# A change to a kernel

A Trainium2 kernel in raw Bass for eight cores. Each change is traced through the code before it is run; then its result is given, and at the end why.

## The inputs

From the reference program:

~~~python
kernel_name = 'mk_flamingo_gated_d4_seqx_r8_32a6c6'
~~~

The reference program's inputs, by name, type and shape, before any split over the cores:

~~~text
x: float32 [16, 64, 512]
ctx_4096: float32 [16, 64, 512]
pos_BxS2: int32 [16, 64]
mask_BxSxS2_ik0: int32 [16, 64, 64]
g_xattn: float32 [4]
g_ffn: float32 [4]
L0_xattn_Wq: float32 [512, 4096]
L0_xattn_Wk: float32 [512, 512]
L0_xattn_Wv: float32 [512, 512]
L0_xattn_Wo: float32 [4096, 512]
L0_ffn_w_gate: float32 [256, 512]
L0_ffn_s_wgate: float32 [256]
L0_ffn_w_up: float32 [256, 512]
L0_ffn_s_wup: float32 [256]
L0_ffn_w_down: float32 [512, 256]
L0_ffn_s_wdown: float32 [512]
L0_ffn_inv_gate: float32 [512]
L0_ffn_inv_up: float32 [512]
L0_ffn_inv_inter: float32 [256]
L1_xattn_Wq: float32 [512, 4096]
L1_xattn_Wk: float32 [512, 1024]
L1_xattn_Wv: float32 [512, 1024]
L1_xattn_Wo: float32 [4096, 512]
L1_ffn_W_org: float32 [512, 512]
L1_ffn_lora_down: float32 [8, 512, 64]
L1_ffn_lora_up: float32 [8, 64, 512]
L1_ffn_lora_keys: float32 [8, 128]
L1_ffn_Wq: float32 [128, 512]
L2_xattn_Wq: float32 [1536, 512]
L2_xattn_Wk: float32 [384, 512]
L2_xattn_Wv: float32 [384, 512]
L2_xattn_Wo: float32 [512, 1536]
L2_ffn_W_base: float32 [512, 512]
L2_ffn_b_base: float32 [512]
L2_ffn_W_router: float32 [8, 512]
L2_ffn_A: float32 [8, 16, 512]
L2_ffn_B: float32 [8, 512, 16]
L3_ffn_w_gate_up: float32 [2752, 512]
L3_ffn_w_down: float32 [512, 1376]
~~~

## The kernel

This version passes the check below. Parts that the changes do not touch are left out, as marked.

~~~python
from contextlib import ExitStack
import numpy as np
import concourse.bass as bass
from concourse import mybir
CORES = 8
P = 128
B, S, D = 16, 64, 512
BC = B // CORES
KC = D // P
G = 4
BANK = 512
MASKED = -1.0e9
# ... lines 13 to 25 left out
POSITIONS = 512
HD = (128, 128, 96)
# ... lines 28 to 31 left out
RAW_SLOTS, SPLIT_SLOTS = 7, 4
F32, F32R, BF16 = mybir.dt.float32, mybir.dt.float32r, mybir.dt.bfloat16
I32, U32 = mybir.dt.int32, mybir.dt.uint32
# ... lines 35 to 41 stand in the diff
    return min(GATE3, I3 - m * GATE3)
def chunk_rows(c):
    return min(P, I3 - c * P)
def signals(step):
    kind = step[0]
    if kind == "WARM":
        return {}
    if kind == "DARK":
        return dict(dve=["dark"])
    if kind == "GLOW":
        return dict(pe=["lit"])
    if kind == "HI":
        return dict(act=["hi"])
    if kind == "LO":
        return dict(dve=["lo"])
    if kind == "LN":
        root = ["half", "guess", "a", "y", "t", "q", "r"]
# ... lines 59 to 66 stand in the diff
        return dict(pe=["table"], dve=["table"])
    if kind == "HOT":
        return dict(dve=["pos", "neg", "wrap", "clip", "hot"])
    if kind == "MASK":
        return dict(dve=["ones"])
    if kind == "BLANK":
        return dict(pool=["blank"])
    if kind == "KEYS":
        return dict(pe=["made"]) if step[1] == 1 else dict(pe=["made"], act=["out"])
    if kind == "KROPE":
        return dict(dve=["cosed", "sined"], pool=["out"])
    if kind == "KTURN":
        return dict(pe=["turned"], act=["out"])
    if kind == "VALUES":
        return dict(pe=["made"], act=["out"])
    if kind == "QUERIES":
        return dict(pe=["made"]) if step[1] == 1 else dict(pe=["made"], act=["out"])
    if kind == "QROPE":
        return dict(dve=["cosed", "sined"], pool=["out"])
    if kind == "QTURN":
        return dict(pe=["turned"], act=["out"]) if step[1] == 1 else dict(pe=["turned"], dve=["out"])
    if kind == "FILL":
        return dict(pool=["filled"])
# ... lines 90 to 92 left out
        return dict(pe=["made"], dve=["max", "bias"], act=["exp"])
    if kind == "SCALE":
        return dict(dve=["inv"], pool=["p"])
    if kind == "PTURN":
        return dict(pe=["turned"], act=["out"])
    if kind == "PV":
        return dict(pe=["made"], act=["hi"], dve=["lo"])
    if kind == "WO":
        return dict(pe=["made"])
    if kind in ("OUT", "ADD1", "ADD3"):
        return dict(dve=["x"])
    if kind == "QUANT0":
        return dict(pool=["product1"], dve=["product0"] + [w + c for w in ("amax", "scale", "inverse", "scaled", "rounded", "q")
                                                           for c in "01"])
    if kind == "QTURN0":
        return dict(pe=["turned"], act=["out"])
    if kind == "GATE0":
        return dict(pe=["made"], act=["tanh"], dve=["gate", "up", "silu", "gated", "clipped"])
    if kind == "QUANT0I":
        return dict(dve=["product", "amax", "scale", "inverse", "scaled", "rounded", "q"])
    if kind == "DOWN0":
        return dict(pe=["made"], dve=["scaled", "x"])
    if kind in ("LORA1", "BASE1", "BASE1LO", "UP1", "BASE2", "BASE2LO"):
        return dict(pe=["made"])
    if kind in ("MEAN1", "ROUTE1"):
        return dict(pe=["made"], dve=["out"])
    if kind == "SCORE1":
        return dict(pe=["made"], act=["exp"], dve=["max", "bias", "inv", "coef"])
    if kind == "COEF1":
        return dict(dve=["out"])
    if kind == "HTURN1":
        return dict(pe=["turned"], act=["hi"], dve=["lo"])
    if kind == "ROUTE2":
        return dict(pe=["made"], dve=["top", "where", "index", "gap", "den", "w1", "w2", "o1", "o2", "w", "hw"], act=["exp"])
    if kind == "BIAS2":
        return dict(pool=["gated", "x"])
    if kind == "HTURN2":
        return dict(pe=["turned"], act=["hi"], dve=["lo"])
    if kind == "ADD2":
        return dict(pe=["made"], dve=["x"])
    if kind == "CONTEXT3":
        return dict(pe=["k", "kswap", "v0", "v1"], act=["v0", "v1"])
    if kind == "FORWARD3":
        return dict(pe=["q"], act=["q"], dve=["same", "swap"])
    if kind == "INVERSE3":
        return dict(pe=["corr"], act=["corr"])
    if kind == "LAGS3":
        return dict(dve=["top", "shift", "rest", "weights", "sum", "inv", "w"], act=["exp"])
    if kind == "WTURN3":
        return dict(pe=["turned"], act=["out"])
    if kind == "MIX3":
        return dict(pe=["w0", "s0", "w1", "s1"], dve=["w0", "s0", "w1", "s1"])
    if kind == "RESULT3":
        return dict(pe=["made"], dve=["x"])
    if kind == "GATE3":
        return dict(pe=["made"], act=["tanh"], dve=["gated", "h"])
    if kind == "HTURN3":
        return dict(pe=["turned"], act=["hi"], dve=["lo"])
    if kind == "DOWN3":
        return dict(pe=["made"])
    raise ValueError(kind)
def banks(step):
    kind = step[0]
    me = lambda bank, who, event: {bank: (who, step, event)}
    if kind in ("WARM", "GLOW"):
# ... lines 158 to 163 left out
        bank = "q%d" % (step[2] % 2)
# ... lines 165 to 170 left out
        bank = "q%d" % (step[2] % 2)
# ... lines 172 to 226 left out
def tiles_of(step):
    kind = step[0]
    if kind == "KEYS":
        _, lay, h = step
        return [(("k", lay, h if lay == 1 else 0), KC * G * HD[lay])]
    if kind == "VALUES":
        _, lay, h = step
# ... lines 234 to 244 left out
    if kind in ("BASE1", "BASE1LO"):
# ... lines 246 to 250 left out
    if kind in ("BASE2", "BASE2LO"):
        return [(("base2",), KC * D)]
    if kind == "ADD2":
        return [(("up2",), D)]
    if kind == "GATE3":
        return [(("gate3", step[1]), KC * 2 * gate_columns(step[1]))]
# ... lines 257 to 266 stand in the diff
        """lo q w lo hi s lo hi o n t lo v hi hi lo lo""")
TAIL = ("""QUERIES:0:7 ROPE PTURN:0:5 hi SCORES:0:6 lo WO:0:4 SCALE:0:6 QTURN:0:7 lo hi PV:0:5 lo lo hi
    PTURN:0:6 hi SCORES:0:7 lo WO:0:5 SCALE:0:7 lo hi PV:0:6 lo lo hi KEYS:1:0 PTURN:0:7 hi lo WO:0:6 lo
    hi PV:0:7 lo lo hi hi lo hi VALUES:1:0 WO:0:7 lo hi hi""",
        """FILL:1:7 PTURN:1:5 hi SCORES:1:6 QTURN:1:7 lo hi WO:1:4 SCALE:1:6 PV:1:5 hi hi lo lo PTURN:1:6 hi
    SCORES:1:7 lo hi WO:1:5 SCALE:1:7 lo PV:1:6 hi hi lo lo PTURN:1:7 hi lo hi WO:1:6 lo hi PV:1:7 hi lo
    lo lo hi hi WO:1:7 lo hi hi""",
# ... lines 274 to 280 stand in the diff
FEED1 = """OUT:1 WARM:v:8:3 LN:f1 lo TURN:f1 MEAN1 LORA1 hi ROUTE1 SCORE1 BASE1 COEF1 lo lo hi HTURN1 BASE1LO
    UP1 lo lo hi hi lo ADD1 WARM:v:14:4 LN:a2 TURN:a2 hi hi lo lo"""
FEED2 = """OUT:2 LN:f2 CONTEXT3 TURN:f2 BIAS2 ROUTE2 BASE2 hi HTURN2 BASE2LO hi lo ADD2 WARM:v:14:5"""
MIX = """LN:a3 hi lo FORWARD3 WARM:v:4:6 hi hi hi lo lo INVERSE3 WARM:v:28:7 LAGS3 lo WTURN3 hi hi lo lo MIX3
    RESULT3 WARM:v:8:8"""
FEED3 = """hi hi lo lo LN:f3 hi hi lo lo TURN:f3 GATE3:0 hi hi lo lo GATE3:1 hi hi lo lo GATE3:2 HTURN3:0 hi lo
    lo GATE3:3 HTURN3:1 hi hi hi lo lo GATE3:4 HTURN3:2 hi hi lo lo GATE3:5 HTURN3:3 hi hi hi lo lo
# ... lines 288 to 294 stand in the diff
    n, ahead = GROUPS[lay], AHEAD[lay]
    beside = BESIDE.split()
    of_group = {"q": ("QUERIES", ahead), "t": ("QTURN", 1), "s": ("SCORES", 0), "n": ("SCALE", 0), "r": ("QROPE", ahead), "f": ("FILL", 1),
                "w": ("PTURN", -1), "v": ("PV", -1), "o": ("WO", -2)}
    steps = words(HEAD[lay])
# ... lines 300 to 310 left out
def plan():
    main = words(START)
    for lay, feed in enumerate((FEED0, FEED1, FEED2)):
# ... lines 314 to 316 left out
    for step in main:
# ... lines 318 to 322 left out
    his = [("HI", i, h) for i in range(len(tiles)) for h in range(2)]
    los = [("LO", i, h) for i in range(len(tiles)) for h in range(2)]
    def split(queue, before=None):
        while queue and (before is None or queue[0][1] <= before):
            kind, i, h = queue[0]
            free = i < SPLIT_SLOTS or last_use[tiles[i - SPLIT_SLOTS][0]] in used
            if kind == "HI" and not free or kind == "LO" and ("HI", i, h) not in used:
# ... lines 330 to 335 left out
    for step in main:
# ... lines 337 to 340 left out
        else:
            for tile in tiles_of(step):
                split(his, tiles.index(tile))
                split(los, tiles.index(tile))
            steps.append(step)
# ... lines 346 to 352 stand in the diff
    steps, tiles, last_use = plan()
    tile_at = {name: i for i, (name, _) in enumerate(tiles)}
    number, events = dict.fromkeys(ENGINES, 0), {}
    for step in steps:
# ... lines 357 to 361 left out
    for step in steps:
        for bank, reader in banks(step).items():
            bank_before[step, bank] = taken.get(bank)
            if reader is not None:
                taken[bank] = reader
    def at(who, step, event):
        return events[who, step, event]
    with ExitStack() as ctx:
        def sb(name, cols, dt=F32, stack=ctx):
            return stack.enter_context(nc.sbuf_tensor(name, [P, cols], dt))
        def sem(name):
            return ctx.enter_context(nc.semaphore(name))
        done = {e: sem(e + "_done") for e in ENGINES}
        pe_done, act_done, dve_done, pool_done = (done[e] for e in ENGINES)
        loaded = {name: sem("loaded_" + name) for name, *_ in INPUTS}
        tile_in = [sem("tile_in%d" % i) for i in range(RAW_SLOTS)]
# ... lines 378 to 385 stand in the diff
        raw = [sb("raw%d" % i, TILE) for i in range(RAW_SLOTS)]
        split = [sb("split%d" % i, 2 * TILE, F32R) for i in range(SPLIT_SLOTS)]
        qn = [sb("qn%d" % i, G * P) for i in range(2)]
        turned = [sb("rotary%d" % i, G * P) for i in range(2)]
        rope, pos, hot = sb("rope_sb", POSITIONS // P * 2 * P), sb("pos_sb", 3 * P), sb("hot", POSITIONS)
        cossin = sb("cossin", 2 * P)
        mraw, valid = sb("mask_sb", BC * S, I32), sb("valid", BC * S, I32)
        route1, bias2 = sb("route1_sb", KC * ROUTER + EXPERTS + P), sb("bias2_sb", D + 16)
        shared = ExitStack()
        inv0 = sb("inv0", 3 * D + 3 * I0, F32, shared)
        shared.close()
        four = sb("four", 14 * P)
        sb("place_of_inv0", 3 * D + 3 * I0 - 14 * P, F32)
        attn = ExitStack()
        KT, V = sb("KT", 8 * P, F32, attn), sb("V", 8 * P, F32, attn)
        inner = ExitStack()
        QT = [sb("QT%d" % i, BC * G * S, F32, inner) for i in range(2)]
        prob = [sb("prob%d" % i, BC * (G // 2 * P + S), F32, inner) for i in range(2)]
        PT = sb("PT", G * P, F32, inner)
# ... lines 405 to 410 left out
        gu0, th0, in0, y0 = sb("gu0", 2 * I0, F32, ff0), sb("th0", I0, F32, ff0), sb("in0", I0, F32, ff0), sb("y0", D, F32, ff0)
        sc0 = sb("sc0", 16, F32, ff0)
        ff0.close()
        ff1 = ExitStack()
        mean1, same1 = sb("mean1", KC * P, F32, ff1), sb("same1", P, F32, ff1)
        q1, rt1 = sb("q1", P, F32, ff1), sb("rt1", 32, F32, ff1)
        h1, hT1 = sb("h1", D, F32, ff1), sb("hT1", 2 * D, F32R, ff1)
# ... lines 418 to 420 left out
        va3 = [sb("va3_%d" % i, D, F32, l3) for i in range(2)]
        ff2 = ExitStack()
        h2, hT2, rt2, ix2 = sb("h2", P, F32, ff2), sb("hT2", 2 * P, F32R, ff2), sb("rt2", 64, F32, ff2), sb("ix2", 8, U32, ff2)
        ff2.close()
        qa3, pr3, co3, ex3 = sb("qa3", D, F32, l3), sb("pr3", 6 * D, F32, l3), sb("co3", D, F32, l3), sb("ex3", D, F32, l3)
        w3, wT3, top3, sm3 = sb("w3", D, F32, l3), sb("wT3", D, F32, l3), sb("top3", 64, F32, l3), sb("sm3", 16, F32, l3)
        l3.close()
        th3, t3 = sb("th3", GATE3), sb("t3", GATE3)
        h3 = [sb("h3_%d" % i, GATE3) for i in range(2)]
# ... lines 430 to 446 stand in the diff
            for step in steps:
                if step[0] in handlers:
                    handlers[step[0]](step)
        def counter(me):
            count = [0]
            def one(step, event):
                count[0] += 1
                assert events[me, step, event] == count[0], (me, step, event)
                return 1
            return one
        block = ctx.enter_context(nc.Block())
        @block.sync
        def _(sp):
            waiting = list(INPUTS)
            offset = 0
            for i in range(len(tiles) + 1):
                while waiting and (waiting[0][3] <= i or i == len(tiles)):
# ... lines 464 to 466 left out
                    sp.dma_start(loads[name], dram[name]).then_inc(loaded[name], 16)
# ... lines 468 to 487 left out
        def _(pe):
# ... lines 489 to 496 left out
            def tile_halves(name):
                i = tile_at[name]
                pe.wait_ge(act_done, at("act", ("HI", i, 0), "hi"))
                return splitv[i % SPLIT_SLOTS], at("act", ("HI", i, 1), "hi"), [at("dve", ("LO", i, h), "lo") for h in range(2)]
            def tile_hi(name):
                i = tile_at[name]
                pe.wait_ge(act_done, at("act", ("HI", i, 1), "hi"))
                return splitv[i % SPLIT_SLOTS], at("dve", ("LO", i, 1), "lo")
            def three(out, lhs, rhs, first=True, last=True, lhs_hi=None, lhs_lo=None, rhs_lo=None, part=slice(3), rhs_hi=None, rhs_lo_first=None):
# ... lines 506 to 508 left out
                for a, b, lo in passes[part]:
# ... lines 510 to 513 left out
                    for i in range(len(lhs)):
# ... lines 515 to 520 left out
                        mm = pe.matmul(out, lhs[i][a], rhs[i][b], start=first and i == a == b == 0,
                                       stop=last and i == len(lhs) - 1 and (a, b) == passes[2][:2])
                return mm
            def transposed(tag):
# ... lines 525 to 531 stand in the diff
                for i in range(n):
                    pe.matmul(bank[name][:, 0:P], ident[:, :], ident[:, :], start=True, stop=True)
            def glow(step):
                _, name, n = step
                pe.wait_ge(dve_done, at("dve", ("DARK",), "dark"))
                for i in range(n):
                    mm = pe.matmul(bank[name][:, 0:P], hot[:, 0:P], hot[:, 0:P], start=True, stop=True)
                mm.then_inc(pe_done, one(step, "lit"))
            def turn(step):
# ... lines 541 to 554 stand in the diff
                pe.wait_ge(loaded["rope"], 16)
                pe.wait_ge(dve_done, at("dve", ("HOT",), "hot"))
                n = POSITIONS // P
                for c in range(n):
                    mm = pe.matmul(bank["t"][:, 0:2 * P], hot[:, c * P:(c + 1) * P], rope[:, c * 2 * P:(c + 1) * 2 * P],
# ... lines 560 to 569 stand in the diff
                w, w_lo = tile_hi(tiles_of(step)[0][0])
                o = "q%d" % (h % 2)
                bank_free(step, o)
                n, hd = G * HD[lay], HD[lay]
                if lay == 1:
                    three(bank[o][:, :], [[ctxTv[:, a, k, :] for a in range(2)] for k in range(KC)],
                          [[w[:, a, k * n:(k + 1) * n] for a in range(2)] for k in range(KC)], rhs_lo=w_lo).then_inc(pe_done, one(step, "made"))
                    return
                for i in range(2):
                    c = (2 * h + i) * hd
                    mm = three(bank[o][0:hd, i * 2 * P:(i + 1) * 2 * P], [[w[:, a, k * n + c:k * n + c + hd] for a in range(2)] for k in range(KC)],
                               [[both_of[:, a, k, :] for a in range(2)] for k in range(KC)], lhs_lo=w_lo)
                mm.then_inc(pe_done, one(step, "made"))
            def keys_turn(step):
                h = step[1]
                pe.wait_ge(pool_done, at("pool", ("KROPE", h), "out"))
                bank_free(step, "t")
                for c in range(G):
                    mm = pe.transpose(bank["t"][:, c * P:(c + 1) * P], qn[h][:, c * P:(c + 1) * P], ident[:, :])
# ... lines 589 to 599 stand in the diff
                _, lay, g = step
                latents_in = transposed(("a", lay))
                if lay == g == 0:
# ... lines 603 to 606 left out
                o, n = "q%d" % (g % 2), G * HD[lay]
# ... lines 608 to 610 left out
            def queries_turn(step):
# ... lines 612 to 614 left out
                else:
                    pe.wait_ge(act_done, at("act", ("QUERIES", lay, g), "out"))
                bank_free(step, "t")
                hd = HD[lay]
                for c in range(G):
                    mm = pe.transpose(bank["t"][0:hd, c * P:(c + 1) * P], qn[g % 2][:, c * hd:(c + 1) * hd], ident[:, :])
                mm.then_inc(pe_done, one(step, "turned"))
            def scores(step):
                _, lay, g = step
                who = "act" if lay == 1 else "dve"
                pe.wait_ge(done[who], at(who, ("QTURN", lay, g), "out"))
                if g == 0:
                    pe.wait_ge(act_done, at("act", ("KTURN", 1) if lay == 1 else ("KEYS", lay, 1), "out"))
                o, hd, kv = "s%d" % (g % 2), HD[lay], kv_of(lay, g)
# ... lines 629 to 638 stand in the diff
                _, lay, g = step
                pe.wait_ge(pool_done, at("pool", ("SCALE", lay, g), "p"))
                bank_free(step, "p")
                for t in range(G):
                    mm = pe.transpose(bank["p"][:, t * P:(t + 1) * P], prob[g % 2][:, t * P:(t + 1) * P], ident[:, :])
                mm.then_inc(pe_done, one(step, "turned"))
            def probs_values(step):
                _, lay, g = step
                pe.wait_ge(act_done, at("act", ("PTURN", lay, g), "out"))
                if g == 0:
                    pe.wait_ge(act_done, at("act", ("VALUES", lay, 1), "out"))
                bank_free(step, "v")
                hd, kv, n = HD[lay], kv_of(lay, g), G * S
                for b in range(BC):
                    v0 = kv * P if lay == 1 else b * G * hd + kv * hd
                    mm = pe.matmul(bank["v"][0:hd, b * n:(b + 1) * n], V[:, v0:v0 + hd], PT[:, b * n:(b + 1) * n],
                                   start=True, stop=True)
                mm.then_inc(pe_done, one(step, "made"))
            def output(step):
# ... lines 658 to 662 left out
                hd = HD[lay]
# ... lines 664 to 666 left out
            def quants_turn(step):
# ... lines 668 to 671 left out
                for k in range(KC if c < 2 else I0 // P):
                    mm = pe.transpose(bank[o][:, k * P:(k + 1) * P], q0[:, c * D + k * P:c * D + (k + 1) * P], ident[:, :])
                mm.then_inc(pe_done, one(step, "turned"))
            def quantized(out, c, w, w_lo, n, k0, width):
                for a in range(2):
                    if a == 1:
                        pe.wait_ge(dve_done, w_lo)
                    for k in range(n):
                        mm = pe.matmul(out, qT0[:, c * D + k * P:c * D + (k + 1) * P], w[:, a, k * D + k0:k * D + k0 + width],
                                       start=k == 0 and a == 0, stop=k == n - 1 and a == 1)
                return mm
            def gate0(step):
# ... lines 684 to 687 left out
                for c in range(2):
                    mm = quantized(bank["v"][:, c * I0:(c + 1) * I0], c, w, w_lo, KC, c * I0, I0)
                mm.then_inc(pe_done, one(step, "made"))
# ... lines 691 to 714 left out
            def mean1_(step):
                pe.wait_ge(loaded["route1"], 16)
                pe.wait_ge(dve_done, at("dve", ("LN", ("f", 1)), "same"))
                bank_free(step, "s0")
                for k in range(KC):
                    mm = pe.matmul(bank["s0"][:, k * P:(k + 1) * P], zn[:, k * P:(k + 1) * P], same1[:, :], start=True, stop=True)
                mm.then_inc(pe_done, one(step, "made"))
            def route1_(step):
                bank_free(step, "s1")
                pe.wait_ge(dve_done, at("dve", ("MEAN1",), "out"))
                for k in range(KC):
                    mm = pe.matmul(bank["s1"][:, 0:P], route1[:, k * ROUTER:(k + 1) * ROUTER], mean1[:, k * P:(k + 1) * P],
                                   start=k == 0, stop=k == KC - 1)
                mm.then_inc(pe_done, one(step, "made"))
# ... lines 729 to 733 left out
            def h_turn1(step):
                pe.wait_ge(dve_done, at("dve", ("COEF1",), "out"))
                bank_free(step, "v")
                for k in range(KC):
                    mm = pe.transpose(bank["v"][:, k * P:(k + 1) * P], h1[:, k * P:(k + 1) * P], ident[:, :])
                mm.then_inc(pe_done, one(step, "turned"))
# ... lines 740 to 745 left out
            def h_turn2(step):
                pe.wait_ge(dve_done, at("dve", ("ROUTE2",), "hw"))
                bank_free(step, "t")
                pe.transpose(bank["t"][:, 0:P], h2[:, :], ident[:, :]).then_inc(pe_done, one(step, "turned"))
# ... lines 750 to 754 left out
            FO = lambda i: four[:, i * P:(i + 1) * P]
            def context3(step):
                pe.wait_ge(loaded["fourier"], 16)
                for o, i, event in (("s0", 0, "k"), ("s1", 1, "kswap"), ("p", 4, "v0"), ("v", 5, "v1")):
                    bank_free(step, o)
                    pe.matmul(bank[o][:, :], FO(i), ctxn[:, :], start=True, stop=True).then_inc(pe_done, one(step, event))
            def forward3(step):
                pe.wait_ge(dve_done, at("dve", ("LN", ("a", 3)), "z"))
                bank_free(step, "q0")
                pe.matmul(bank["q0"][:, :], FO(0), zn[:, :], start=True, stop=True).then_inc(pe_done, one(step, "q"))
            def inverse3(step):
                pe.wait_ge(dve_done, at("dve", ("FORWARD3",), "swap"))
                bank_free(step, "q1")
                for c in range(KC):
                    for i in range(2):
                        mm = pe.matmul(bank["q1"][:, c * P:(c + 1) * P], pr3[:, (4 + i) * D + c * P:(4 + i) * D + (c + 1) * P], FO(2 + i),
                                       start=i == 0, stop=i == 1)
                mm.then_inc(pe_done, one(step, "corr"))
            def weights_turn3(step):
                pe.wait_ge(dve_done, at("dve", ("LAGS3",), "w"))
                bank_free(step, "t")
                for c in range(KC):
                    mm = pe.transpose(bank["t"][:, c * P:(c + 1) * P], w3[:, c * P:(c + 1) * P], ident[:, :])
                mm.then_inc(pe_done, one(step, "turned"))
# ... lines 779 to 786 left out
            def result3(step):
                bank_free(step, "o")
                for b in range(2):
                    for i, name in enumerate("ws"):
                        pe.wait_ge(dve_done, at("dve", ("MIX3",), "%s%d" % (name, b)))
                        mm = pe.matmul(bank["o"][:, :], FO(10 + 2 * b + i), pr3[:, (2 * b + i) * D:(2 * b + i + 1) * D],
                                       start=b + i == 0, stop=b + i == 2)
                mm.then_inc(pe_done, one(step, "made"))
# ... lines 795 to 802 left out
            def h_turn3(step):
# ... lines 804 to 807 left out
                for i in range(-(-gate_columns(m) // P)):
                    n = chunk_rows(2 * m + i)
                    mm = pe.transpose(bank[o][0:n, i * P:(i + 1) * P], h3[m % 2][:, i * P:i * P + n], ident[:, :])
                mm.then_inc(pe_done, one(step, "turned"))
            def down3(step):
# ... lines 813 to 818 left out
                own = range(4 * d, min(4 * d + 4, CHUNKS3))
# ... lines 820 to 824 left out
            run("pe", dict(WARM=warm, GLOW=glow, TURN=turn, ROPE=rope_tables, KEYS=keys, KTURN=keys_turn, VALUES=values, QUERIES=queries, QTURN=queries_turn,
                           SCORES=scores, PTURN=probs_turn, PV=probs_values, WO=output, QTURN0=quants_turn, GATE0=gate0, DOWN0=down0,
# ... lines 827 to 830 left out
        def _(act):
            one = counter("act")
            def copy(dst, src, step, event, **scaled):
                act.activation(dst, src, ACT.Copy, **scaled).then_inc(act_done, one(step, event))
# ... lines 835 to 837 left out
            def split_hi(step):
# ... lines 839 to 843 left out
                if i >= SPLIT_SLOTS:
                    act.wait_ge(pe_done, at("pe", last_use[tiles[i - SPLIT_SLOTS][0]], "made"))
                copy(splitv[i % SPLIT_SLOTS][:, 0, half(i, h)], raw[i % RAW_SLOTS][:, half(i, h)], step, "hi")
# ... lines 847 to 862 stand in the diff
            def keys(step):
                _, lay, h = step
                if lay == 1:
                    return
                act.wait_ge(pe_done, at("pe", step, "made"))
                copy(KT[0:HD[lay], h * BANK:(h + 1) * BANK], bank["q%d" % h][0:HD[lay], :], step, "out")
            def keys_turn(step):
                h = step[1]
                act.wait_ge(pe_done, at("pe", step, "turned"))
                copy(KT[:, h * BANK:(h + 1) * BANK], bank["t"][:, :], step, "out")
            def values(step):
# ... lines 874 to 880 stand in the diff
                    return
                act.wait_ge(pe_done, at("pe", step, "made"))
                if g >= 2:
                    act.wait_ge(pe_done, at("pe", ("QTURN", lay, g - 2), "turned"))
                copy(qn[g % 2][:, 0:G * HD[lay]], bank["q%d" % (g % 2)][:, 0:G * HD[lay]], step, "out")
# ... lines 886 to 902 left out
            def probs_values(step):
                _, lay, g = step
                hd = HD[lay]
# ... lines 906 to 953 left out
            def weights_turn3(step):
                act.wait_ge(pe_done, at("pe", step, "turned"))
                copy(wT3[:, :], bank["t"][:, :], step, "out")
            def gate3(step):
# ... lines 958 to 962 left out
                else:
                    act.wait_ge(dve_done, at("dve", ("LN", ("f", 3)), "tanh"))
                act.activation(th3[:, 0:n], bank[GATE_BANKS[m % 3]][:, 0:n], ACT.Tanh, scale=ln[:, 9:10]).then_inc(act_done, one(step, "tanh"))
            hv3 = hT3[:, :].rearrange("p (a c) -> p a c", a=2)
            def h_turn3(step):
                m = step[1]
# ... lines 969 to 975 stand in the diff
        @block.vector
        def _(dve):
# ... lines 978 to 983 left out
            def split_lo(step):
                _, i, h = step
                dve.wait_ge(act_done, at("act", ("HI", i, h), "hi"))
                w = splitv[i % SPLIT_SLOTS]
                dve.tensor_tensor(w[:, 1, half(i, h)], raw[i % RAW_SLOTS][:, half(i, h)], f(w[:, 0, half(i, h)]), ALU.subtract
# ... lines 989 to 992 left out
            def norm(step):
                tag = step[1]
                if tag == ("a", 0):
                    dve.wait_ge(loaded["x"], 16)
# ... lines 997 to 1000 left out
                if tag in CENTRED:
                    dve.tensor_scalar(zn[:, :], x[:, :], ln[:, 6:7], None, ALU.subtract).then_inc(dve_done, one(step, "z"))
# ... lines 1003 to 1010 left out
                if tag not in CENTRED:
                    dst = zb if tag == ("f", 0) else zn
                    then(step, "z", dve.tensor_scalar(dst[:, :], x[:, :], ln[:, 6:7], root, ALU.subtract, ALU.mult))
                if tag in (("f", 1), ("f", 2)):
                    dve.wait_ge(act_done, at("act", ("GATES",), "gates"))
                    dve.tensor_tensor(scaled_gate, root, tg[:, 4 + tag[1]:5 + tag[1]], ALU.mult).then_inc(dve_done, one(step, "gate"))
                if tag == ("f", 1):
                    dve.wait_ge(loaded["route1"], 16)
                    dve.tensor_scalar(same1[:, :], route1[:, KC * ROUTER + EXPERTS:KC * ROUTER + EXPERTS + P], root, None, ALU.mult
                                      ).then_inc(dve_done, one(step, "same"))
                if tag == ("f", 3):
                    dve.tensor_scalar(half_root, root, 0.5, None, ALU.mult).then_inc(dve_done, one(step, "tanh"))
# ... lines 1023 to 1030 stand in the diff
                dve.wait_ge(loaded["pos"], 16)
                dve.wait_ge(loaded["gates"], 16)
                pf, ng = pos[:, P:2 * P], pos[:, 2 * P:3 * P]
                then(step, "pos", dve.tensor_copy(pf, pos[:, 0:P].bitcast(I32)))
# ... lines 1035 to 1037 left out
                for c in range(POSITIONS // P):
                    ins = dve.tensor_scalar(hot[:, c * P:(c + 1) * P], pf, gates[:, 8 + c:9 + c], None, ALU.is_equal)
# ... lines 1040 to 1043 left out
            def mask(step):
                dve.wait_ge(loaded["mask"], 16)
                ins = dve.tensor_scalar(valid[:, :], mraw[:, :], 0.0, None, ALU.not_equal)
                ins.then_inc(dve_done, one(step, "ones"))
            def rotate(step, o):
                dve.wait_ge(pe_done, at("pe", ("QUERIES" if step[0] == "QROPE" else "KEYS", 1, step[1]), "made"))
# ... lines 1050 to 1064 left out
            def queries_turn(step):
# ... lines 1066 to 1068 left out
                hd = HD[lay]
# ... lines 1070 to 1072 left out
                dve.tensor_copy(QT[g % 2][0:hd, :].rearrange("p (b g q) -> p b g q", b=BC, g=G),
                                bank["t"][0:hd, :].rearrange("p (g b q) -> p b g q", g=G, b=BC)).then_inc(dve_done, one(step, "out"))
# ... lines 1075 to 1091 left out
            def probs_values(step):
                _, lay, g = step
                hd = HD[lay]
# ... lines 1095 to 1098 left out
            def out(step):
                lay = step[1]
                dve.wait_ge(pe_done, at("pe", ("WO", lay, GROUPS[lay] - 1), "made"))
                dve.wait_ge(act_done, at("act", ("GATES",), "gates"))
                gated_add(step, bank["o"][:, :], tg[:, lay:lay + 1])
            def quantize(step, chains):
                name = lambda what, c: what + c[0]
                cols = lambda t, c: t[:, c[2]:c[2] + c[3]]
                own = lambda what, c: at("dve", step, name(what, c))
                for c in chains:
                    if c[0] == "1":
                        dve.wait_ge(pool_done, at("pool", step, "product1"))
                    else:
                        dve.wait_ge(dve_done, own("product", c))
                    dve.tensor_reduce(sc0[:, 6 + c[1]:7 + c[1]], cols(q0t, c), AX_X, ALU.max, apply_absolute_value=True
                                      ).then_inc(dve_done, one(step, name("amax", c)))
                for c in chains:
                    dve.wait_ge(dve_done, own("amax", c))
                    dve.tensor_scalar(sc0[:, 2 * c[1]:2 * c[1] + 1], sc0[:, 6 + c[1]:7 + c[1]], 1.0 / QMAX, 1e-8, ALU.mult, ALU.max
                                      ).then_inc(dve_done, one(step, name("scale", c)))
                for c in chains:
                    dve.wait_ge(dve_done, own("scale", c))
                    dve.reciprocal(sc0[:, 2 * c[1] + 1:2 * c[1] + 2], sc0[:, 2 * c[1]:2 * c[1] + 1]).then_inc(dve_done, one(step, name("inverse", c)))
                for c in chains:
                    dve.wait_ge(dve_done, own("inverse", c))
                    dve.tensor_scalar(cols(q0t, c), cols(q0t, c), sc0[:, 2 * c[1] + 1:2 * c[1] + 2], QMAX, ALU.mult, ALU.min
                                      ).then_inc(dve_done, one(step, name("scaled", c)))
                for c in chains:
                    dve.wait_ge(dve_done, own("scaled", c))
                    dve.tensor_scalar(cols(q0t, c), cols(q0t, c), -QMAX, MAGIC, ALU.max, ALU.add).then_inc(dve_done, one(step, name("rounded", c)))
                for c in chains:
                    dve.wait_ge(dve_done, own("rounded", c))
                    dve.tensor_scalar(cols(q0, c), cols(q0t, c), MAGIC, None, ALU.subtract).then_inc(dve_done, one(step, name("q", c)))
            def quant0(step):
                dve.wait_ge(loaded["ffn0"], 16)
                dve.tensor_tensor(q0t[:, 0:D], zb[:, :], inv0[:, 0:D], ALU.mult).then_inc(dve_done, one(step, "product0"))
                quantize(step, [("0", 0, 0, D), ("1", 1, D, D)])
            def gate0(step):
                dve.wait_ge(pe_done, at("pe", step, "made"))
                for c, event in enumerate(("gate", "up")):
                    own = slice(c * I0, (c + 1) * I0)
# ... lines 1140 to 1173 left out
            def h_turn1(step):
                dve.wait_ge(act_done, at("act", step, "hi"))
                dve.tensor_tensor(hT1[:, D:2 * D], bank["v"][:, :], f(hT1[:, 0:D]), ALU.subtract).then_inc(dve_done, one(step, "lo"))
# ... lines 1177 to 1179 left out
            def route2(step):
                n, rt, b = EXPERTS * RANK, rt2, bank["q0"]
                dve.wait_ge(pe_done, at("pe", step, "made"))
                dve.wait_ge(loaded["bias2"], 16)
# ... lines 1184 to 1198 left out
            def h_turn2(step):
                dve.wait_ge(act_done, at("act", step, "hi"))
                dve.tensor_tensor(hT2[:, P:2 * P], bank["t"][:, 0:P], f(hT2[:, 0:P]), ALU.subtract).then_inc(dve_done, one(step, "lo"))
# ... lines 1202 to 1210 left out
            def lags3(step):
# ... lines 1212 to 1218 left out
                dve.tensor_tensor(per_channel(ex3[:, :]), per_channel(co3[:, :]), lead, ALU.subtract).then_inc(dve_done, one(step, "shift"))
                for c in range(n):
                    ins = dve.match_replace(w3[:, c * S:(c + 1) * S], top3[:, 8 * c:8 * c + 8], co3[:, c * S:(c + 1) * S], FAR)
                ins.then_inc(dve_done, one(step, "rest"))
                dve.wait_ge(dve_done, at("dve", step, "rest"))
# ... lines 1224 to 1248 left out
            def h_turn3(step):
                m = step[1]
                n, rows = -(-gate_columns(m) // P) * P, chunk_rows(2 * m)
                dve.wait_ge(act_done, at("act", step, "hi"))
                own = slice(m * GATE3, m * GATE3 + n)
# ... lines 1254 to 1258 left out
            run("dve", dict(LO=split_lo, DARK=dark, LN=norm, TURN=turn, HOT=rope_hot, ROPE=rope_table, MASK=mask, KROPE=keys_rope, QROPE=queries_rope,
                            QTURN=queries_turn, SCORES=scores, SCALE=inverse_sums, PV=probs_values, OUT=out, QUANT0=quant0, GATE0=gate0,
# ... lines 1261 to 1264 left out
        def _(pool):
# ... lines 1266 to 1294 left out
            def quant0(step):
                pool.wait_ge(loaded["ffn0"], 16)
                pool.wait_ge(dve_done, at("dve", ("LN", ("f", 0)), "z"))
                pool.tensor_tensor(q0t[:, D:2 * D], zb[:, :], inv0[:, D:2 * D], ALU.mult).then_inc(pool_done, one(step, "product1"))
            def bias2_add(step):
                pool.wait_ge(loaded["bias2"], 16)
                pool.wait_ge(act_done, at("act", ("GATES",), "gates"))
                pool.tensor_scalar(bias2[:, 0:D], bias2[:, 0:D], tg[:, 6:7], None, ALU.mult).then_inc(pool_done, one(step, "gated"))
                pool.wait_ge(pool_done, at("pool", step, "gated"))
                pool.wait_ge(dve_done, at("dve", ("LN", ("f", 2)), "z"))
                pool.tensor_tensor(x[:, :], x[:, :], bias2[:, 0:D], ALU.add).then_inc(pool_done, one(step, "x"))
            run("pool", dict(BLANK=blank, KROPE=keys_rope, QROPE=queries_rope, FILL=fill_masked, SCALE=scale_probs, QUANT0=quant0, BIAS2=bias2_add))
def constants():
# ... lines 1308 to 1312 left out
    def fourier(n):
# ... lines 1314 to 1318 left out
        swap = np.concatenate([imag[:, fc], real[:, fs]], 1)
# ... lines 1320 to 1328 left out
    fwd, swap, same, cross = fourier(2 * S)
# ... lines 1330 to 1349 left out
def lay_out_weights(a):
    _, tiles, _ = plan()
    w = {}
    for lay in range(3):
# ... lines 1354 to 1356 left out
    def tile(name):
        kind = name[0]
        if kind in ("q", "k", "v"):
            n = G * HD[name[1]]
            return chunks(w[kind, name[1]][:, name[2] * n:(name[2] + 1) * n])
        if kind == "o":
            hd = HD[name[1]]
            rows = w["o", name[1]][name[2] * G * hd:(name[2] + 1) * G * hd]
# ... lines 1365 to 1389 left out
    return np.concatenate([np.ascontiguousarray(t).reshape(-1) for t in laid])
def lay_out(a):
    rope, four = constants()
    rows = lambda *v: np.ascontiguousarray(np.broadcast_to(np.concatenate(v)[None, :], (P, sum(len(t) for t in v))))
    row_numbers = np.arange(P, dtype=np.float32)[:, None] + P * np.arange(8, dtype=np.float32)[None, :]
    same_batch = np.kron(np.eye(BC, dtype=np.float32), np.full((S, S), 1.0 / S, np.float32))
    every = {
        "weights": lay_out_weights(a), "ident": np.eye(P, dtype=np.float32),
        "gates": np.concatenate([rows(a["g_xattn"], a["g_ffn"]), row_numbers], 1), "rope": rope,
        "ffn0": rows(a["L0_ffn_inv_gate"], a["L0_ffn_inv_up"], a["L0_ffn_s_wgate"], a["L0_ffn_s_wup"],
                     a["L0_ffn_inv_inter"], a["L0_ffn_s_wdown"]),
        "route1": np.concatenate([chunks(a["L1_ffn_Wq"].T), a["L1_ffn_lora_keys"].T, same_batch], 1),
        "bias2": rows(a["L2_ffn_b_base"], np.arange(16, dtype=np.float32)), "fourier": four,
    }
    cores = []
    for core in range(CORES):
# ... lines 1406 to 1411 stand in the diff
    import concourse.bacc as bacc
    from concourse.bass_utils import run_bass_kernel_spmd
    cores = lay_out({k: np.asarray(v) for k, v in inputs.items()})
# ... lines 1415 to 1419 left out
    return np.concatenate([r["y"].reshape(BC, S, D) for r in out.results], 0)
~~~

## The check

Each version is built for the chip and then run in the instruction-level simulator with its race detector on. The run must end, and the outputs must be finite and agree with the reference within bounds. A version can fail by a data race, a semaphore race, a deadlock, NaN or inf, wrong values, a read of memory that it has not written, or a refusal by the build. The simulator fills memory that was never written with NaN and refuses most reads of bytes that still belong to an earlier tile.

## Change 1, to the kernel above

~~~diff
--- before.py
+++ after.py
@@ -35,7 +35,7 @@
 ALU, ACT, AX_X = mybir.AluOpType, mybir.ActivationFunctionType, mybir.AxisListType.X
 ENGINES = ("pe", "act", "dve", "pool")
 def TURN_BANK(tag):
-    return "p" if tag == "ctx" else "t"
+    return "p" if tag == "swap" else "t"
 def kv_of(lay, g):
     return g * KV[lay] // GROUPS[lay]
 def gate_columns(m):
@@ -59,8 +59,6 @@
         return dict(dve=["stats", "moments", "z"] + root + CENTRED[step[1]] if step[1] in CENTRED else ["stats", "moments"] + root + ["z"])
     if kind == "TURN":
         return dict(pe=["turned"], act=["hi0", "hi1"], dve=["lo"])
-    if kind == "SPREAD":
-        return dict(act=["spread"])
     if kind == "GATES":
         return dict(act=["gates"])
     if kind == "ROPE":
@@ -257,10 +255,10 @@
     if kind == "DOWN3":
         return [(("down3", step[1]), min(4, CHUNKS3 - 4 * step[1]) * D)]
     return []
-START = """DARK GLOW:v:16 LN:a0 TURN:a0 hi lo hi lo TURN:ctx WARM:v:4:0 SPREAD:a0 hi hi SPREAD:ctx GATES"""
-HEAD = ("""QUERIES:0:0 hi hi lo lo hi hi VALUES:0:0 VALUES:0:1 hi hi lo lo KEYS:0:0 KEYS:0:1 hi hi lo QTURN:0:0 hi lo""",
+START = """DARK GLOW:v:16 LN:a0 TURN:a0 hi lo hi lo TURN:swap WARM:v:4:0 hi lo hi lo GATES"""
+HEAD = ("""QUERIES:0:0 hi hi VALUES:0:0 lo VALUES:0:1 hi hi lo lo KEYS:0:0 KEYS:0:1 hi hi lo QTURN:0:0 hi lo""",
         """QUERIES:1:0 hi hi lo lo QROPE:0 BLANK FILL:1:0 QUERIES:1:1 hi lo hi QROPE:1 hi lo QTURN:1:0 hi lo""",
-        """SPREAD:a2 QUERIES:2:0 hi hi lo lo VALUES:2:0 VALUES:2:1 hi hi lo lo KEYS:2:0 KEYS:2:1 hi hi lo lo
+        """QUERIES:2:0 hi hi lo lo VALUES:2:0 VALUES:2:1 hi hi lo lo KEYS:2:0 KEYS:2:1 hi hi lo lo
     QTURN:2:0 hi lo""")
 BODY = ("""q w hi s lo hi o n t lo v x hi hi lo lo""",
         """q w f hi hi s lo hi o n r t lo v hi lo hi hi""",
@@ -274,7 +272,7 @@
         """QUERIES:2:3 PTURN:2:1 hi SCORES:2:2 lo hi WO:2:0 SCALE:2:2 QTURN:2:3 lo PV:2:1 hi hi lo lo PTURN:2:2
     hi SCORES:2:3 lo hi WO:2:1 SCALE:2:3 lo PV:2:2 hi hi lo lo PTURN:2:3 hi lo hi WO:2:2 lo PV:2:3 hi hi
     lo lo hi lo hi WO:2:3 lo hi hi""")
-BESIDE = """- - MASK HOT - -"""
+BESIDE = """- TURN:ctx MASK HOT - -"""
 FEED0 = """OUT:0 LN:f0 KEYS:1:1 VALUES:1:1 WARM:p:14:0 hi hi QUANT0 hi hi QTURN0:0 lo lo QTURN0:1 lo lo KROPE:0
     GATE0 hi hi WARM:p:12:1 QUANT0I lo lo KROPE:1 KTURN:0 QTURN0:2 hi hi DOWN0 KTURN:1 hi hi LN:a1 lo hi
     TURN:a1 lo lo hi lo"""
@@ -288,7 +286,7 @@
     DOWN3:0 HTURN3:4 hi lo lo DOWN3:1 HTURN3:5 hi hi lo lo ADD3 DOWN3:2"""
 def step_of(word):
     kind, *rest = word.split(":")
-    return (kind, *(int(r) if r.isdigit() else r if r == "ctx" or len(r) == 1 else (r[0], int(r[1])) for r in rest))
+    return (kind, *(int(r) if r.isdigit() else r if r in ("ctx", "swap") or len(r) == 1 else (r[0], int(r[1])) for r in rest))
 def words(text):
     return [w if w in ("hi", "lo") else step_of(w) for w in text.split()]
 def attention(lay):
@@ -346,7 +344,7 @@
             used.add(step)
     assert not his and not los
     return steps, tiles, last_use
-INPUTS = [("x", D, F32, 0), ("ident", P, F32, 0), ("ctx", D, F32, 0), ("gates", 16, F32, 1), ("pos", P, I32, 8),
+INPUTS = [("x", D, F32, 0), ("ident", P, F32, 0), ("swap", D, F32, 0), ("gates", 16, F32, 1), ("ctx", D, F32, 8), ("pos", P, I32, 8),
           ("rope", POSITIONS // P * 2 * P, F32, 8), ("mask", BC * S, I32, 8), ("ffn0", 3 * D + 3 * I0, F32, 12),
           ("route1", KC * ROUTER + EXPERTS + P, F32, 26), ("bias2", D + 16, F32, 32), ("fourier", 14 * P, F32, 36)]
 def build(nc, dram, y):
@@ -378,8 +376,8 @@
         first_half = sem("first_half")
         stored = sem("stored")
         x, ctxn, zn = sb("x_sb", D), sb("ctx_sb", D), sb("zn", D)
-        zT, ctxT = sb("zT", 2 * KC * P, F32R), sb("ctxT", 2 * KC * P, F32R)
-        hid = sb("hid", 2 * KC * BC * 2 * S, F32R)
+        swapn = sb("swap_sb", D)
+        both, ctxT = sb("both", 2 * KC * BC * 2 * S, F32R), sb("ctxT", 2 * KC * P, F32R)
         ident, gates, tg = sb("ident_sb", P), sb("gates_sb", 16), sb("tanh_gates", 8)
         ln, lni = sb("ln", 16), sb("lni", 2, I32)
         mx, bias, ssum, sinv = (sb(n, 2 * G) for n in ("mx", "bias", "ssum", "sinv"))
@@ -430,17 +428,21 @@
         hT3 = sb("hT3", 2 * CHUNKS3 * P, F32R)
         bank = {n: ctx.enter_context(nc.psum_tensor("bank_" + n, [P, BANK], F32))
                 for n in ("q0", "q1", "t", "s0", "s1", "p", "v", "o")}
-        zTv, ctxTv = (t[:, :].rearrange("p (a k t) -> p a k t", a=2, k=KC) for t in (zT, ctxT))
-        keys_of = hid[:, :].rearrange("p (a k b c) -> p a k b c", a=2, k=KC, b=BC)
-        both_of = hid[:, :].rearrange("p (a k c) -> p a k c", a=2, k=KC)
+        ctxTv = ctxT[:, :].rearrange("p (a k t) -> p a k t", a=2, k=KC)
+        both_of = both[:, :].rearrange("p (a k c) -> p a k c", a=2, k=KC)
+        four_of = both[:, :].rearrange("p (a k c t) -> p a k c t", a=2, k=KC, c=2 * BC)
+        latent_of, swapped_of = four_of[:, :, :, 0:4:3, :], four_of[:, :, :, 1:3, :]
         splitv = [w[:, :].rearrange("p (a c) -> p a c", a=2) for w in split]
         otv = [o[:, :].rearrange("p (a g b q) -> p a g b q", a=2, g=G, b=BC) for o in OT]
         f = lambda t: t.bitcast(F32)
+        ctx_of = ctxT[:, :].rearrange("p (a k c t) -> p a k c t", a=2, k=KC, c=BC)
+        turned_to = lambda tag, a: {"ctx": ctx_of, "swap": swapped_of}.get(tag, latent_of)[:, a]
+        turned_in = lambda tag: bank[TURN_BANK(tag)][:, :].rearrange("p (k c t) -> p k c t", k=KC, c=BC)
         own_keys = lambda t: t[:, :].rearrange("p (b c) -> p b c", b=BC)[:, :, 0:G // 2 * P].rearrange("p b (j k) -> p b j k", j=G // 2)[:, :, :, 0:S]
         blocks = lambda t, n: t.rearrange("p (b j k) -> p b j k", b=BC, k=n)
         heads = lambda t, lay: t[:, 0:G * HD[lay]].rearrange("p (g d) -> p g d", g=G)
         scale_of = lambda lay: float(1.0 / np.sqrt(HD[lay]))
-        loads = {"ident": ident[:, :], "ctx": ctxn[:, :], "x": x[:, :], "gates": gates[:, :], "pos": pos[:, 0:P].bitcast(I32),
+        loads = {"ident": ident[:, :], "ctx": ctxn[:, :], "swap": swapn[:, :], "x": x[:, :], "gates": gates[:, :], "pos": pos[:, 0:P].bitcast(I32),
                  "rope": rope[:, :], "mask": mraw[:, :], "ffn0": inv0[:, :], "route1": route1[:, :], "bias2": bias2[:, :],
                  "fourier": four[:, :]}
         def run(me, handlers):
@@ -525,7 +527,7 @@
                 pe.wait_ge(act_done, at("act", ("TURN", tag), "hi0"))
                 return dict(lhs_hi=at("act", ("TURN", tag), "hi1"), lhs_lo=at("dve", ("TURN", tag), "lo"))
             def latents():
-                return [[zTv[:, a, k, :] for a in range(2)] for k in range(KC)]
+                return [[latent_of[:, a, k] for a in range(2)] for k in range(KC)]
             def warm(step):
                 _, name, n, _ = step
                 bank_free(step, name)
@@ -541,14 +543,14 @@
                 tag = step[1]
                 if tag == ("a", 0):
                     pe.wait_ge(loaded["ident"], 16)
-                if tag == "ctx":
-                    pe.wait_ge(loaded["ctx"], 16)
+                if tag in ("ctx", "swap"):
+                    pe.wait_ge(loaded[tag], 16)
                 else:
                     pe.wait_ge(dve_done, at("dve", ("LN", tag), "z"))
                 o = TURN_BANK(tag)
                 bank_free(step, o)
                 for k in range(KC):
-                    mm = pe.transpose(bank[o][:, k * P:(k + 1) * P], (ctxn if tag == "ctx" else zn)[:, k * P:(k + 1) * P], ident[:, :])
+                    mm = pe.transpose(bank[o][:, k * P:(k + 1) * P], {"ctx": ctxn, "swap": swapn}.get(tag, zn)[:, k * P:(k + 1) * P], ident[:, :])
                 mm.then_inc(pe_done, one(step, "turned"))
             def rope_tables(step):
                 bank_free(step, "t")
@@ -560,10 +562,7 @@
                                    start=c == 0, stop=c == n - 1)
                 mm.then_inc(pe_done, one(step, "table"))
             def tokens(lay):
-                if lay == 1:
-                    pe.wait_ge(dve_done, at("dve", ("TURN", "ctx"), "lo"))
-                else:
-                    pe.wait_ge(act_done, at("act", ("SPREAD", "ctx" if lay == 0 else ("a", lay)), "spread"))
+                pe.wait_ge(dve_done, at("dve", ("TURN", ("swap", "ctx", ("a", 2))[lay]), "lo"))
             def keys(step):
                 _, lay, h = step
                 tokens(lay)
@@ -589,11 +588,14 @@
                 mm.then_inc(pe_done, one(step, "turned"))
             def values(step):
                 _, lay, h = step
-                tokens(lay)
+                if (lay, h) == (0, 0):
+                    pe.wait_ge(dve_done, at("dve", ("TURN", ("a", 0)), "lo"))
+                else:
+                    tokens(lay)
                 w, w_lo = tile_hi(tiles_of(step)[0][0])
                 o, n = "s%d" % h, G * HD[lay]
                 bank_free(step, o)
-                rows = [[ctxTv[:, a, k, :] if lay == 1 else keys_of[:, a, k, h, :] for a in range(2)] for k in range(KC)]
+                rows = [[ctxTv[:, a, k, :] if lay == 1 else (swapped_of if h else latent_of)[:, a, k] for a in range(2)] for k in range(KC)]
                 three(bank[o][:, 0:n], rows, [[w[:, a, k * n:(k + 1) * n] for a in range(2)] for k in range(KC)], rhs_lo=w_lo
                       ).then_inc(pe_done, one(step, "made"))
             def queries(step):
@@ -629,10 +631,11 @@
                 bank_free(step, o)
                 for b in range(BC):
                     n = S if lay == 1 else P
-                    k0 = kv * P + b * S if lay == 1 else (kv * BC + b) * P
+                    keys_b = (KT[0:hd, kv * P + b * S:kv * P + (b + 1) * S] if lay == 1 else
+                              KT[0:hd, kv * BC * P:(kv + 1) * BC * P].rearrange("p (c t) -> p c t", c=2 * BC)[:, b:b + 3:2, :])
                     for j in range(G // 2):
                         t = b * (G // 2) + j
-                        mm = pe.matmul(bank[o][:, t * n:(t + 1) * n], QT[g % 2][0:hd, t * P:(t + 1) * P], KT[0:hd, k0:k0 + n],
+                        mm = pe.matmul(bank[o][:, t * n:(t + 1) * n], QT[g % 2][0:hd, t * P:(t + 1) * P], keys_b,
                                        start=True, stop=True)
                 mm.then_inc(pe_done, one(step, "made"))
             def probs_turn(step):
@@ -847,16 +850,7 @@
             def turn(step):
                 act.wait_ge(pe_done, at("pe", step, "turned"))
                 for h in range(2):
-                    own = slice(h * D // 2, (h + 1) * D // 2)
-                    copy((ctxT if step[1] == "ctx" else zT)[:, own], bank[TURN_BANK(step[1])][:, own], step, "hi%d" % h)
-            def spread(step):
-                act.wait_ge(dve_done, at("dve", ("TURN", step[1]), "lo"))
-                if step[1] == ("a", 2):
-                    act.wait_ge(pe_done, at("pe", ("KEYS", 0, 1), "made"))
-                i = 0 if step[1] == "ctx" else 1
-                act.activation(hid[:, :].rearrange("p (n b s t) -> p n b s t", n=2 * KC, b=BC, s=2)[:, :, :, i, :],
-                               (zT if i else ctxT)[:, :].rearrange("p (n b t) -> p n b t", n=2 * KC, b=BC), ACT.Copy
-                               ).then_inc(act_done, one(step, "spread"))
+                    copy(turned_to(step[1], 0)[:, h * KC // 2:(h + 1) * KC // 2], turned_in(step[1])[:, h * KC // 2:(h + 1) * KC // 2], step, "hi%d" % h)
             def gate_tanh(step):
                 act.wait_ge(loaded["gates"], 16)
                 act.activation(tg[:, :], gates[:, 0:8], ACT.Tanh).then_inc(act_done, one(step, "gates"))
@@ -874,7 +868,11 @@
                 _, lay, h = step
                 n = G * HD[lay]
                 act.wait_ge(pe_done, at("pe", step, "made"))
-                copy(V[:, h * n:(h + 1) * n], bank["s%d" % h][:, 0:n], step, "out")
+                if lay == 1:
+                    copy(V[:, h * n:(h + 1) * n], bank["s%d" % h][:, 0:n], step, "out")
+                else:
+                    act.activation(V[0:S, h * n:(h + 1) * n], bank["s%d" % h][0:S, 0:n], ACT.Copy)
+                    copy(V[S:P, (1 - h) * n:(2 - h) * n], bank["s%d" % h][S:P, 0:n], step, "out")
             def queries(step):
                 _, lay, g = step
                 if lay == 1:
@@ -969,7 +967,7 @@
                 n, rows = -(-gate_columns(m) // P) * P, chunk_rows(2 * m)
                 act.wait_ge(pe_done, at("pe", step, "turned"))
                 copy(hv3[0:rows, 0, m * GATE3:m * GATE3 + n], bank[("t", "p")[m % 2]][0:rows, 0:n], step, "hi")
-            run("act", dict(HI=split_hi, TURN=turn, SPREAD=spread, GATES=gate_tanh, KEYS=keys, KTURN=keys_turn, VALUES=values, QUERIES=queries,
+            run("act", dict(HI=split_hi, TURN=turn, GATES=gate_tanh, KEYS=keys, KTURN=keys_turn, VALUES=values, QUERIES=queries,
                             SCORES=exp, PTURN=probs_turn, PV=probs_values, QTURN0=quants_turn, QTURN=queries_turn, GATE0=gate0,
                             SCORE1=route1_exp, HTURN1=h_turn1, ROUTE2=route2, HTURN2=h_turn2, CONTEXT3=context3, FORWARD3=forward3,
                             INVERSE3=inverse3, LAGS3=lags3, WTURN3=weights_turn3, GATE3=gate3, HTURN3=h_turn3))
@@ -1023,8 +1021,7 @@
                     then(step, "gated", dve.scalar_tensor_tensor(half_square, root, 0.5, root, ALU.mult, ALU.mult))
             def turn(step):
                 dve.wait_ge(act_done, at("act", step, "hi1"))
-                t = ctxT if step[1] == "ctx" else zT
-                dve.tensor_tensor(t[:, D:2 * D], bank[TURN_BANK(step[1])][:, :], f(t[:, 0:D]), ALU.subtract).then_inc(dve_done, one(step, "lo"))
+                dve.tensor_tensor(turned_to(step[1], 1), turned_in(step[1]), f(turned_to(step[1], 0)), ALU.subtract).then_inc(dve_done, one(step, "lo"))
             def dark(step):
                 dve.memset(hot[:, 0:P], 0.0).then_inc(dve_done, one(step, "dark"))
             def rope_hot(step):
@@ -1406,6 +1403,7 @@
         own = slice(core * BC, (core + 1) * BC)
         mask = a["mask_BxSxS2_ik0"][own].transpose(1, 0, 2).reshape(S, BC * S)
         cores.append(dict(every, x=a["x"][own].reshape(P, D), ctx=a["ctx_4096"][own].reshape(P, D),
+                          swap=a["ctx_4096"][own][::-1].reshape(P, D),
                           pos=rows(a["pos_BxS2"][own].reshape(-1)), mask=np.concatenate([mask] * (P // S), 0)))
     return [{k: np.ascontiguousarray(v) for k, v in core.items()} for core in cores]
 def kernel(**inputs):
~~~

### Trace

1. The diff in order.
- `TURN_BANK`: bank "p" for tag "swap"; "ctx" goes to "t".
- `signals`: SPREAD removed.
- START, HEAD, BESIDE: TURN:swap replaces TURN:ctx, TURN:ctx moves into layer 0's body, and hi/lo words change.
- `step_of`: accepts "swap".
- INPUTS: new "swap" at tile 0; "ctx" at tile 8.
- Buffers: `zT` and `hid` go, `swapn` and `both` come.
- Views: `four_of`, `latent_of`, `swapped_of`, `ctx_of`, `turned_to`, `turned_in`, and `loads`.
- PE: `latents`, `turn`, `tokens`, `values`, `scores`.
- ACT: `turn`, `values`; `spread` removed. DVE: `turn`.
- Host: a "swap" array.

2. Layout of `both`. Columns are 2*KC*BC*2*S = 2*4*2*2*64 = 2048. `four_of` has a=2, k=4, c=4, t=64. Slice `0:4:3` gives blocks 0 and 3; `1:3` gives blocks 1 and 2. The host sends `a["ctx_4096"][own][::-1]`, so rows 0-63 are ctx of batch 1 and rows 64-127 ctx of batch 0. Per k the blocks are therefore x0, ctx1, ctx0, x1.

3. Do the scores take the right keys? `keys` writes `bank[o][0:hd, i*2*P:(i+1)*2*P]` from all 256 columns of `both_of`, and ACT copies 512 columns to `KT[.., h*BANK..]`. Head kv is at kv*256. `keys_b` takes `b:b+3:2`: b=0 gives blocks 0, 2 = x0, ctx0; b=1 gives 1, 3 = ctx1, x1. Each batch meets its own tokens, 128 keys, matching the output width n=128. The key order differs from the old ctx-then-x, which matters only if the values or a mask disagree.

4. Do the values follow that order? For h=0 the rows are `latent_of`, so s0 holds x0 in partitions 0-63 and x1 in 64-127. ACT writes `V[0:S, 0:n]` = x0 and `V[S:P, n:2n]` = x1. For h=1 the rows are ctx1, ctx0: `V[0:S, n:2n]` = ctx1, `V[S:P, 0:n]` = ctx0. PV reads `v0 = b*G*hd + kv*hd`, so b=0 sees x0, ctx0 and b=1 sees ctx1, x1: the scores' order exactly. With hd=128, n=512 and 2n=1024, the size of `V`; with hd=96, n=384. FILL words occur only in layer 1, whose path is unchanged, so softmax over reordered keys gives the same sum.

5. The first of the two ACT writes carries no increment. PE waits on `("VALUES", lay, 1)` "out", which the second write raises. The Trainium skill's PSUM page calls ScalarE's queue strict FIFO and says engine-attached updates fire on completion. The later write of the same engine carries the increment, so a count reached there covers the earlier one. Each write starts input and output on one partition, 0 or 64, and reads PSUM into SBUF. The reader of bank s0/s1 is released by the same event.

6. Who waits on what now? `tokens(0)` waits for DVE's TURN:swap "lo". START has TURN:a0 before TURN:swap, so DVE raises a0's "lo" first and the later count implies it; KEYS:0 may read all four blocks. `tokens(1)` waits for TURN:ctx, `tokens(2)` for TURN:a2. VALUES:0:0 reads only latent blocks and waits for a0's "lo"; VALUES:0:1 calls `tokens(0)`. `transposed` still gates QUERIES by hi0, hi1 and lo. ACT's halves are `h*KC//2` in k, that is k=0,1 then k=2,3, as the old column halves were.

7. Can a later TURN overwrite blocks still being read? TURN:a1 has ACT writing blocks 0 and 3 after `pe` "turned". Those transposes follow KEYS:0:1 and VALUES:0:1 in PE order, and the skill's TensorE page states that matmuls complete in program order. DVE's "lo" write follows ACT's hi1. This covers the removed SPREAD wait on KEYS:0:1. Blocks 1 and 2 are written only by TURN:swap, so layer 2 finds the context there, as the removed code left it in `hid`.

8. Does ACT's swap write race with QUERIES:0:0, which PE may be reading then? QUERIES reads blocks 0 and 3, ACT writes 1 and 2. The address hulls overlap, the bytes do not. VALUES:0:0 likewise reads blocks 0 and 3 only. Between these two SBUF accesses a race needs shared bytes, and there are none.

9. Banks. TURN:swap writes "p", then ACT copies it, then DVE reads after `hi1`. ACT and DVE are thus ordered within the bank. TURN:ctx now uses "t", beside QTURN; `bank_free(step, o)` precedes both. The lines of `banks` for TURN are left out; the diff does not alter them and `TURN_BANK` is the shared name.

10. Could ctx's late load deadlock? It is issued at i=8, and MASK and HOT already depend on inputs of that threshold. Reaching i=8 means tile 7 was issued, which needs raw slot 0 back, hence tile 0's HI and LO. Tile 0 is QUERIES:0:0's tile, split before that step. TURN:ctx stands in the body, entered after all of HEAD. No cycle appears. CONTEXT3 reads `ctxn` with no own ctx wait, but PE passed `loaded[tag]` in TURN:ctx earlier. TURN:swap uses `ident`, waited for in TURN:a0.

11. Do the changed hi/lo words strand a split? Before each consuming step `split(his, tiles.index(tile))` and the same for `los` force what is missing. START now runs four HI and four LO, tiles 0 and 1, within four split slots. How a word meets a slot that is not free is in lines left out.

12. Operand legality. `turned_to` is [p, k, c, t], three free dims, for the latent tags with strides 256, 192, 1; the DVE scalar-operand page names `tensor_tensor`'s layout as three 3-D patterns, and dim 0 remains the partition. Only one DVE input is PSUM. `latent_of[:, a, k]` as a stationary operand and `keys_b` as a moving one have two free dims, [2, 64], 128 elements each; the SBUF page's operand form of step/count pairs holds them. The Trainium skill does not give a dimension limit for a stationary load. All later dims stay within a row.

13. Names and space. `zTv`, `keys_of` and `hid` lose every printed use; left-out lines cannot be checked. Columns change by -1024 (`zT`) and +512 (`swapn`), with `both` equal to the old `hid`, so space shrinks. `swap` is in INPUTS, `loads` and each core's dict; the DRAM declarations are in lines left out.

14. Weighing. No printed line gives a fault. The riskiest new access is PE's strided read of `both` in KEYS:0 across blocks turned by two steps; the `tokens` wait on TURN:swap "lo", raised after a0's "lo" on the same engine, closes it. Residual risk is a builder limit on the two-dim stationary operand. The forecast is a pass.

Verdict before the run: it passes the check (chance of passing: 83 in 100).

### Result

The version was refused by the build.

~~~text
AssertionError: matmul: the stationary operand (lhsT) lowers to [[2048, 128], [192, 2], [1, 64]], which must be a [K, M] pattern with exactly one free dimension (got 3 dims including the partition dim); slice or rearrange lhsT so its free dims merge (the compiler back end: "RHS AP can only have one free dimension")
  line 828, in _: run("pe", dict(WARM=warm, GLOW=glow, TURN=turn, ROPE=rope_tables, KEYS=keys, KTURN=keys_turn, VALUES=values, QUERIES=queries, QTURN=queries_turn,
  line 451, in run: handlers[step[0]](step)
  line 611, in queries: three(bank[o][:, 0:n], latents(), [[w[:, a, k * n:(k + 1) * n] for a in range(2)] for k in range(KC)], **latents_in, rhs_lo=w_lo
  line 523, in three: mm = pe.matmul(out, lhs[i][a], rhs[i][b], start=first and i == a == b == 0,
~~~

## Trying a fix

The message refuses the stationary operand of QUERIES, where `latents()` passes `latent_of[:, a, k]`. Slice `0:4:3` takes blocks 0 and 3 of 64 columns: step 3*64 = 192, count 2, then [1, 64]; 2048 is the row of `both`. These do not merge into one free dimension. The change's `latent_of` line set this off, and `values` repeats it for h=0. Swapped blocks 1 and 2 already merge. The repair tried here makes both pairs contiguous: x0, x1, ctx1, ctx0. `V` still needs x0, ctx0 and ctx1, x1, and every contiguous arrangement reverses one pair. Reordering in the ACT copy to `KT` keeps `scores` and `values` placement: bank blocks 0, 1 go to 0, 3, and blocks 2, 3 to 1, 2. The output and moving sides are not what the message refuses.

~~~diff
--- before.py
+++ after.py
@@ -432,5 +432,5 @@
         both_of = both[:, :].rearrange("p (a k c) -> p a k c", a=2, k=KC)
         four_of = both[:, :].rearrange("p (a k c t) -> p a k c t", a=2, k=KC, c=2 * BC)
-        latent_of, swapped_of = four_of[:, :, :, 0:4:3, :], four_of[:, :, :, 1:3, :]
+        latent_of, swapped_of = four_of[:, :, :, 0:2, :], four_of[:, :, :, 2:4, :]
         splitv = [w[:, :].rearrange("p (a c) -> p a c", a=2) for w in split]
         otv = [o[:, :].rearrange("p (a g b q) -> p a g b q", a=2, g=G, b=BC) for o in OT]
@@ -528,5 +528,5 @@
                 return dict(lhs_hi=at("act", ("TURN", tag), "hi1"), lhs_lo=at("dve", ("TURN", tag), "lo"))
             def latents():
-                return [[latent_of[:, a, k] for a in range(2)] for k in range(KC)]
+                return [[both_of[:, a, k, 0:P] for a in range(2)] for k in range(KC)]
             def warm(step):
                 _, name, n, _ = step
@@ -596,5 +596,5 @@
                 o, n = "s%d" % h, G * HD[lay]
                 bank_free(step, o)
-                rows = [[ctxTv[:, a, k, :] if lay == 1 else (swapped_of if h else latent_of)[:, a, k] for a in range(2)] for k in range(KC)]
+                rows = [[ctxTv[:, a, k, :] if lay == 1 else both_of[:, a, k, h * P:(h + 1) * P] for a in range(2)] for k in range(KC)]
                 three(bank[o][:, 0:n], rows, [[w[:, a, k * n:(k + 1) * n] for a in range(2)] for k in range(KC)], rhs_lo=w_lo
                       ).then_inc(pe_done, one(step, "made"))
@@ -860,5 +860,8 @@
                     return
                 act.wait_ge(pe_done, at("pe", step, "made"))
-                copy(KT[0:HD[lay], h * BANK:(h + 1) * BANK], bank["q%d" % h][0:HD[lay], :], step, "out")
+                dst = KT[0:HD[lay], h * BANK:(h + 1) * BANK].rearrange("p (i c t) -> p i c t", i=2, c=2 * BC)
+                src = bank["q%d" % h][0:HD[lay], :].rearrange("p (i c t) -> p i c t", i=2, c=2 * BC)
+                act.activation(dst[:, :, 0:4:3, :], src[:, :, 0:2, :], ACT.Copy)
+                copy(dst[:, :, 1:3, :], src[:, :, 2:4, :], step, "out")
             def keys_turn(step):
                 h = step[1]
~~~

Each stationary operand of `both` is now 128 contiguous columns. `KT` holds x0, ctx1, ctx0, x1, so `b:b+3:2` still meets the order of `V`. Sizes and event counts stay; each of the four KEYS copies of layers 0 and 2 gains one unincremented ACT write ahead of the signalled one. The main risks are the strided moving operand `keys_b`, not yet reached by the build, and uses of removed views in lines left out. A pass is likely. Chance of passing: 80 in 100.

The patched version passed the check.

The run confirms that contiguous stationary slices and the split copy pass the check; the patched version was not run on a chip. The patch cures the fault and keeps the spread-free layout. It gives up the single ACT instruction for each `KT` copy in layers 0 and 2. The reordering could instead stand in `scores`, with two matmuls for the reversed pair. The hunks in `latents` and `values` were not tested alone.

## Why change 1 failed

The deciding rule comes from the build's message: a matmul's stationary operand, DoubleRow aside, may have exactly one free dimension after lowering. Before the change these lines were safe, because `zTv[:, a, k, :]` was 128 adjacent columns, and `keys_of[:, a, k, h, :]`, the 2*S columns of batch h, was likewise 128 adjacent columns. The `both` buffer kept that for the swapped pair only.

On a chip. The build refuses this version, so no program exists and nothing reaches a chip.

The trace in hindsight. Step 12 reached the place and closed it wrongly. It computed that `latent_of[:, a, k]` "as a stationary operand" has two free dims, then accepted it from the SBUF page's general step/count form. A general operand form does not show that this operand may use two dims. The version before the change sliced `zTv[:, a, k, :]`; step 12 had the outer stride of 192 in hand and could have seen that one-dimensional shape lost. Step 14 kept the limit as residual risk but ranked another access first.

One smaller error, and one argument that holds. Step 14 calls the KEYS:0 read of `both` strided; `both_of[:, a, k, :]` is 256 adjacent columns. Step 5 derives completion of ACT's first, uncounted `V` write from strict FIFO and the later write's increment. Its conclusion stands: the patched version keeps those lines, adds one more uncounted write in ACT's `keys`, and passes. Steps 3 and 4 are right about the key order. `keys_b`, a moving operand with two free dims, stays in the patched version, and the build accepts it there.

To carry over. When a change re-slices a buffer that feeds `matmul` as the stationary operand, work out the lowered pattern of each slice: blocks of several columns that are not adjacent, such as `0:4:3` of the 64-column blocks here, leave two free dimensions, and outside DoubleRow this build accepts one.
